# A change to a kernel

A Trainium2 kernel in raw Bass for eight cores. Each change is traced through the code before it is run; then its result is given, and at the end why.

## The inputs

From the reference program:

~~~python
kernel_name = 'mk_xattn_ffn_d4_seqx_r8_328d9b'
~~~

The reference program's inputs, by name, type and shape, before any split over the cores:

~~~text
x: float32 [32, 64, 128]
ctx_1024: float32 [32, 64, 128]
mask_BxS2_if0: int32 [32, 64]
L0_xattn_Wq: float32 [128, 128]
L0_xattn_bq: float32 [128]
L0_xattn_Wk: float32 [128, 128]
L0_xattn_bk: float32 [128]
L0_xattn_Wv: float32 [128, 128]
L0_xattn_bv: float32 [128]
L0_xattn_Wo: float32 [128, 128]
L0_xattn_bo: float32 [128]
L0_ffn_U1: float32 [128, 32]
L0_ffn_V1: float32 [32, 512]
L0_ffn_b1: float32 [512]
L0_ffn_U2: float32 [512, 32]
L0_ffn_V2: float32 [32, 128]
L0_ffn_b2: float32 [128]
L1_xattn_W_ih: float32 [512, 256]
L1_xattn_W_hh: float32 [512, 128]
L1_xattn_b_ih: float32 [512]
L1_xattn_b_hh: float32 [512]
L1_xattn_Wq: float32 [128, 128]
L1_xattn_Wout: float32 [128, 256]
L1_xattn_b_out: float32 [128]
L1_ffn_up: float32 [8, 256, 128]
L1_ffn_gate: float32 [8, 256, 128]
L1_ffn_down: float32 [8, 128, 256]
L1_ffn_router: float32 [8, 128]
L1_ffn_w_up_s: float32 [256, 128]
L1_ffn_w_gate_s: float32 [256, 128]
L1_ffn_w_down_s: float32 [128, 256]
L2_xattn_igate_kernel: float32 [384, 4]
L2_xattn_igate_bias: float32 [4]
L2_xattn_fgate_kernel: float32 [384, 4]
L2_xattn_fgate_bias: float32 [4]
L2_xattn_outnorm_scale: float32 [128]
L2_ffn_w1: float32 [512, 128]
L2_ffn_conv_w: float32 [512, 1, 3]
L2_ffn_conv_b: float32 [512]
L2_ffn_w2: float32 [128, 512]
L3_xattn_Wk: float32 [128, 128]
L3_xattn_bk: float32 [128]
L3_xattn_Wv: float32 [128, 128]
L3_xattn_bv: float32 [128]
L3_xattn_Wq: float32 [128, 128]
L3_xattn_bq: float32 [128]
L3_xattn_Woff: float32 [80, 128]
L3_xattn_boff: float32 [80]
L3_xattn_Wo: float32 [128, 128]
L3_xattn_bo: float32 [128]
L3_ffn_Wr: float32 [128, 8]
L3_ffn_rb: float32 [8]
L3_ffn_W1: float32 [8, 128, 256]
L3_ffn_W2: float32 [8, 256, 128]
L3_ffn_W3: float32 [8, 128, 256]
L3_ffn_Ws1: float32 [128, 256]
L3_ffn_Ws2: float32 [256, 128]
L3_ffn_Ws3: float32 [128, 256]
~~~

## The kernel

This version passes the check below. Parts that the changes do not touch are left out, as marked.

~~~python
import numpy as np
import concourse.bass as bass
import concourse.mybir as mybir
from concourse.bass_utils import run_bass_kernel_spmd
from contextlib import ExitStack
F32 = mybir.dt.float32
BF16 = mybir.dt.bfloat16
I32 = mybir.dt.int32
ALU = mybir.AluOpType
ACT = mybir.ActivationFunctionType
AX = mybir.AxisListType
NCORES = 8
B_ALL, T, D = 32, 64, 128
B = B_ALL // NCORES
TOK = B * T
LN_EPS, HEAD_EPS = 1e-5, 1e-6
GE = "sem-ge"
MAGIC = 1.5 * 2.0 ** 23
BIG = 1e30
SPLIT = T // 2
# ... lines 21 to 23 left out
NB = B * SPLIT
E, HID = 8, 256
KH = HID // 128
FF, RANK = 512, 32
FB = FF // 128
R, DR = 16, 8
GRP = T // 4
NH, DH = 4, 32
HEADS, HD, NK = 16, 8, 5
HH = HEADS // 2
PTS = HEADS * NK
PAIRS = B // 2
def spread(ap, axis, n):
    shape = list(ap.shape)
    return ap.unsqueeze(axis).broadcast_to(shape[:axis] + [n] + shape[axis:])
def cut(i, n):
    return slice(i * n, i * n + n)
# ... lines 41 to 62 left out
def build(nc, w, mask, out):
    ctx = ExitStack()
    with ctx:
        def sb(name, shape, dt=F32):
            return ctx.enter_context(nc.sbuf_tensor(name, shape, dt))
        def sem(name):
            return ctx.enter_context(nc.semaphore(name))
        ps = ctx.enter_context(nc.psum_tensor("ps", [128, 8, 512], F32))
        v, loaded = {}, {}
        tiles = {}
        for pack, parts in PACKS.items():
            tiles[pack] = sb("pack_" + pack, [128, sum(c for _, _, c in parts)])
            loaded[pack] = sem("loaded_" + pack)
# ... lines 76 to 80 left out
        mask_loaded = sem("mask_loaded")
        out_stored = sem("out_stored")
# ... lines 83 to 85 left out
        x = v["x"]
        x_bt = x.rearrange("p (b t) -> p b t", b=B)
        cT = v["cT"]
        ident = v["ident"]
# ... lines 90 to 98 stand in the diff
            counts["v"] += 1
            ins.then_inc(v_step, 1)
        def end(ins):
            return ins.wait_op(v_step, counts["v"], GE)
        def step(ins):
            begin(end(ins))
        def pstep(pool, ins):
            counts["p"] += 1
            ins.then_inc(p_step, 1)
            pool.wait_ge(p_step, counts["p"])
        LNB = 3
        ln_q, ln_r = sb("ln_q", [128, TOK]), sb("ln_r", [128, TOK])
# ... lines 111 to 120 stand in the diff
            yield h + 1
            nc.scalar.activation(ln_r[:, 0:cols], ps[:, LNB, 256:256 + cols], ACT.Sqrt, bias=eps[:, :]).wait_op(ln_var, n + 1, GE).then_inc(ln_std, 1)
        def ln_vector(dve, n, cols, dst):
            begin(nc.vector.reciprocal(ln_r[:, 0:cols], ln_r[:, 0:cols]).wait_op(ln_std, n + 1, GE))
            shape = list(dst.shape)
            c, r = ps[:, LNB, 0:cols], ln_r[:, 0:cols]
            if len(shape) == 3:
                c, r = [a.rearrange("p (a b) -> p a b", a=shape[1]) for a in (c, r)]
            end(nc.vector.tensor_tensor(dst, c, r, ALU.mult)).then_inc(ln_done, 1)
        def drain(work):
            for _ in work:
                pass
        HAT = NK * HH * T
# ... lines 134 to 153 left out
        STEPS = 4 * 4
# ... lines 155 to 162 left out
        (a1_proj_ready, a1_proj_copied, a1_scored, a1_vt_ready, a1_v_copied, a1_max_ready, a1_shifted, a1_exp_ready, a1_rcp_ready,
         a1_prob_ready, a1_turned, a1_pt_copied, a1_attended, a1_o_copied, a1_out_ready, a1_sum_ready) = [sem("a1_" + s) for s in (
             "proj_ready", "proj_copied", "scored", "vt_ready", "v_copied", "max_ready", "shifted", "exp_ready", "rcp_ready",
             "prob_ready", "turned", "pt_copied", "attended", "o_copied", "out_ready", "sum_ready")]
        v8_zeroed, a1_rest_ready, a1_rest_copied = sem("v8_zeroed"), sem("a1_rest_ready"), sem("a1_rest_copied")
        def a1_project_rows(bank, m, rows, t0, t1):
            src = xn if m == A1_Q else cT
# ... lines 170 to 247 left out
        def a1_values(dve, h):
            if h >= 1:
                dve.wait_ge(a1_attended, h)
            for r in range(2):
                half = slice(64 * r, 64 * r + 64)
                src = ps[half, A1_VT, 0:256].rearrange("p (g j d) -> p j g d", g=2, j=4)[:, :, :, 0:DR]
                dst = a1_v8[half, :, r, 0:DR].rearrange("p (j g) d -> p j g d", g=2)
                nc.vector.tensor_copy(dst, src).wait_op(a1_vt_ready, h + 1, GE).then_inc(a1_v_copied, 1)
# ... lines 256 to 258 left out
        def a1_add(dve, part):
            r = ROUNDS[part]
            y = ps[:, A1_OUT, 0:64 * len(r)].rearrange("p (h j x) -> p j h x", j=B, x=STEPS)
            xs = x.rearrange("p (j h x) -> p j h x", j=B, x=STEPS)[:, :, r.start:r.stop, :]
            dve.wait_ge(a1_out_ready, part + 1)
            for j in range(B):
                ins = nc.vector.scalar_tensor_tensor(xs[:, j], y[:, j], v["bo"], xs[:, j], ALU.add, ALU.add)
# ... lines 266 to 269 left out
            end(ins).then_inc(x_done, 1)
# ... lines 271 to 273 left out
        def a1_copy_probs(act, h):
            if h >= 1:
                act.wait_ge(a1_attended, h)
            nc.scalar.copy(a1_pt[:, :, :].rearrange("p a b -> p (a b)"), ps[:, A1_P, :]).wait_op(a1_turned, h + 1, GE).then_inc(a1_pt_copied, 1)
        def a1_copy_attended(act, h):
            act.wait_ge(a1_attended, h + 1)
            for g in range(4):
                for r in range(2):
                    src = ps[32 * r:32 * r + 32, A1_AV, :].rearrange("p (n k g t) -> p n k g t", n=8, k=4, g=4)[:, :, :, g, :]
                    dst = a1_o[32 * g:32 * g + 32, :, cut(h, 64)].rearrange("p k (n q t) -> p q n k t", q=2, t=4)[:, r, :, :, :]
                    nc.scalar.copy(dst, src).then_inc(a1_o_copied, 1)
        def a1_zero_gpsimd(pool):
            nc.gpsimd.memset(a1_v8[:, :, :, :], 0.0).then_inc(v8_zeroed, 1)
        def a1_normalise(engine, h):
            engine.tensor_tensor(a1_e[:, :, :], a1_e[:, :, :], spread(a1_rcp[:, :], 2, 64), ALU.mult).wait_op(a1_rcp_ready, h + 1, GE).then_inc(a1_prob_ready, 1)
        f2_p, f2_h, f2_q = early(TOK)[0:RANK], early(FB, TOK), early(TOK)[0:RANK]
        f2_p_ready, f2_p_copied, f2_h_ready, f2_gelu_ready, f2_q_ready, f2_q_copied, f2_out_ready = [sem("f2_" + s) for s in (
            "p_ready", "p_copied", "h_ready", "gelu_ready", "q_ready", "q_copied", "out_ready")]
        def f2_tensor(pe, at, part):
# ... lines 293 to 296 left out
            nc.tensor.matmul(ps[0:RANK, 7, 0:n].rearrange("p (b t) -> p b t", b=B), v["u1"], xn_bt[:, :, t0:t1], start=True,
                             stop=True).wait_op(ln_done, 2 * part + 2, GE).then_inc(f2_p_ready, 1)
# ... lines 299 to 311 left out
        def f2_vector(dve, at, part):
# ... lines 313 to 320 left out
            xs = x_bt[:, :, t0:t1]
            nc.vector.scalar_tensor_tensor(xs, ps[:, 3, 256:256 + n].rearrange("p (b t) -> p b t", b=B), v["b2"], xs, ALU.add,
                                           ALU.add).wait_op(f2_out_ready, part + 1, GE).then_inc(x_done, 1)
        def f2_scalar(act, at, part):
# ... lines 325 to 328 left out
            for k in range(FB):
                nc.scalar.activation(f2_h[:, k, 0:n], ps[:, 3 + k, 0:n], ACT.Gelu_apprx_tanh,
                                     bias=v["b1"][:, k:k + 1]).wait_op(f2_h_ready, FB * part + k + 1, GE).then_inc(f2_gelu_ready, 1)
        ROUND = 5
        FIRST_ROUND = (0, 2)
        def early_tensor(pe, part):
# ... lines 335 to 365 left out
            for which in (1, 2):
                yield at + 1
                pe.wait_ge(x_done, done(part, which))
# ... lines 369 to 450 left out
        (l_setup, l_scaled, l_pre_ready, l_pre_copied, l_gates_ready, l_tanh_ready, l_uv_ready, l_cell_ready, l_ct_ready, l_tc_ready, l_h_ready, l_scored, l_hp_ready,
         l_max_ready, l_exp_ready, l_pt_ready, l_sum_ready, l_rcp_ready, l_ctx_ready, l_y_ready, l_yt_ready, l_attn_ready, l_hp_copied, l_zeroed) = [sem("l_" + s) for s in (
             "setup", "scaled", "pre_ready", "pre_copied", "gates_ready", "tanh_ready", "uv_ready", "cell_ready", "ct_ready", "tc_ready", "h_ready", "scored", "hp_ready",
             "max_ready", "exp_ready", "pt_ready", "sum_ready", "rcp_ready", "ctx_ready", "y_ready", "yt_ready", "attn_ready", "hp_copied", "zeroed")]
        l_o_ready = sem("l_o_ready")
# ... lines 456 to 483 left out
        def l_pre_tensor(pe):
            have(pe, "lstm")
            nc.tensor.matmul(ps[:, SC, 0:TOK], v["l_wq"], cT, start=True, stop=True).then_inc(l_pre_ready, 1)
# ... lines 487 to 497 left out
            nc.tensor.matmul(ps[:, SC, L_TOTAL:L_TOTAL + 1], v["mean"], l_pone[:, :], start=True, stop=True)
        l_pone = sb("l_pone", [128, 1])
        def l_pre_vector(dve):
            nc.vector.memset(l_pone[:, :], 1.0).then_inc(l_zeroed, 1)
            nc.vector.tensor_scalar(l_cq[:, :], ps[:, SC, 0:TOK], 0.5, None, ALU.mult).wait_op(l_pre_ready, 1, GE).then_inc(l_pre_copied, 1)
# ... lines 503 to 516 left out
        def l_fill(count):
            for _ in range(count):
                nc.tensor.matmul(ps[:, SC, 128:128 + FILL], l_fill16[:, 0:128], l_fill16[:, 0:FILL], start=True, stop=True)
# ... lines 520 to 564 left out
        def l_step_vector(dve, t, meanwhile):
# ... lines 566 to 568 left out
            begin(nc.vector.transpose(l_ot[:, :], l_tt[:, 3, :]).wait_op(l_o_ready, t + 1, GE))
# ... lines 570 to 579 left out
            nc.vector.scalar_tensor_tensor(l_y[:, :], ctxt[t % 2], l_rcp[:, :], l_hp[:, :], ALU.mult, ALU.add).wait_op(l_ctx_ready, t + 1, GE).then_inc(l_y_ready, 1)
            nc.vector.transpose(l_yt[:, :], l_y[:, :]).wait_op(l_y_ready, t + 1, GE).then_inc(l_yt_ready, 1)
            meanwhile(3 * t + 2)
        def l_step_scalar(act, t, meanwhile):
# ... lines 584 to 587 left out
            nc.scalar.activation(l_p[:, :], score, ACT.Exp, bias=l_nmax[:, :], accum_out=l_sum[:, :]).wait_op(l_max_ready, t + 1, GE).then_inc(l_exp_ready, 1)
# ... lines 589 to 591 left out
        GATE_BANK, UP_BANK, MIX_OUT = (4, 5), 6, 7
# ... lines 593 to 601 left out
        (mx_routed, mx_weights, mx_turned, mx_wrow_ready, mx_spread, mx_xw_ready, mx_gate_ready, mx_up_ready, mx_tanh_ready, mx_product, mx_hid_ready,
         mx_down, mx_picked) = [sem("mx_" + s) for s in ("routed", "weights", "turned", "wrow_ready", "spread", "xw_ready", "gate_ready", "up_ready", "tanh_ready",
                                                         "product", "hid_ready", "down", "picked")]
        ROUTE = 4
        LN_MIX8 = ln_index(2, 0)
        ITEMS = [E] + list(range(E))
# ... lines 608 to 610 left out
        m_shifted, m_exp_ready = sem("m_shifted"), sem("m_exp_ready")
        def mx_picks_gpsimd(pool):
            pick3 = mx_pick[PICK_PARTS]
            pstep(pool, nc.gpsimd.tensor_copy(mx_ident[:, :], ident))
            nc.gpsimd.tensor_copy(mx_pick[1][:, :, :], spread(ident[0:E, 0:E], 2, 128)).then_inc(mx_picked, 1)
            rows = PICK_PARTS * E
            pstep(pool, nc.gpsimd.tensor_copy(pick3[:, :, :], spread(ident[0:rows, 0:E], 2, 128)))
            for part in range(1, PICK_PARTS):
                pstep(pool, nc.gpsimd.tensor_tensor(pick3[:, :, :], pick3[:, :, :], spread(ident[0:rows, cut(part, E)], 2, 128), ALU.add))
            nc.gpsimd.engine_nop().then_inc(mx_picked, 1)
        def mx_sizes(c, second):
            if second:
# ... lines 623 to 633 stand in the diff
            s = "2" if second else "1"
            have(pe, "moe" + s)
            pe.wait_ge(mx_picked, 2)
            nln = LN_MIX8 if second else ln_index(c, 0)
            pe.wait_ge(ln_done, nln + 1)
            for i in range(tiles_):
                mm = nc.tensor.matmul(ps[0:size, LNB, cut(i, E)], mx_xn[:, cut(i, size)], v["router" + s], start=True, stop=True)
            mm.then_inc(mx_routed, 1)
            def weight(kind, e, k):
                if e == E:
# ... lines 644 to 649 stand in the diff
                                          start=True, stop=True)
# ... lines 651 to 656 stand in the diff
                nc.tensor.matmul(ps[:, spread_bank[e % ahead], 0:cols], mx_pick[parts][:, e, :], mx_wrow[0:parts * E, 0:cols],
                                 start=True, stop=True).then_inc(mx_spread, 1)
            def down(i):
                e = ITEMS[i]
                for k in range(KH):
                    mm = nc.tensor.matmul(ps[:, MIX_OUT, 0:cols], weight("down", e, k), mx_hid[i % 2][:, cut(k, cols)],
                                          start=i == 0 and k == 0, stop=i == len(ITEMS) - 1 and k == KH - 1)
# ... lines 664 to 692 left out
                elif i >= 2:
                    down(i - 1)
            yield q + len(ITEMS) + 1
# ... lines 696 to 702 stand in the diff
            have(dve, "moe" + s)
            nln = LN_MIX8 if second else ln_index(c, 0)
            dve.wait_ge(ln_done, nln + 1)
            def weigh(i):
                e = ITEMS[i]
# ... lines 708 to 714 left out
            def product(i):
# ... lines 716 to 721 left out
                nc.vector.tensor_tensor(mx_hid[i % 2][:, 0:KH * cols], th, ps[:, up_bank[i % ahead], 0:KH * cols], ALU.mult).wait_op(mx_up_ready, 9 * n + i + 1, GE).then_inc(mx_hid_ready, 1)
# ... lines 723 to 733 left out
            nc.vector.tensor_copy(mx_wrow[0:parts * E, 0:cols], ps[0:parts * E, LNB, 64:64 + cols]).then_inc(mx_wrow_ready, 1)
# ... lines 735 to 746 left out
            xs = x_bt[:, :, r0:r1]
            nc.vector.tensor_tensor(xs, ps[:, MIX_OUT, 0:cols].rearrange("p (b t) -> p b t", b=B), xs, ALU.add).then_inc(x_done, 1)
        def mx_scalar(act, h, c, second):
# ... lines 750 to 752 left out
            for i in range(len(ITEMS)):
# ... lines 754 to 758 left out
                if i == 0 and second:
                    yield h + ROUTE - 2
                    nc.scalar.activation(m_l[0:size, :, 0:tiles_], m_l[0:size, :, 0:tiles_], ACT.Exp).wait_op(m_shifted, 1, GE).then_inc(m_exp_ready, 1)
# ... lines 762 to 767 left out
        def m4_route(h, dve, logits, tiles_, size, n):
# ... lines 769 to 771 left out
            end(first_best(dve, here(m_logits), m_best[0:size, 0:tiles_], mx_wtok[0:size, 0:tiles_, 0:E], here(m_cand), tiles_, size)).then_inc(mx_weights, 1)
            yield h
        def m8_route(h, dve, logits, tiles_, size, n):
# ... lines 775 to 786 left out
            end(nc.vector.tensor_tensor(l, l, spread(best, 1, 2), ALU.subtract)).then_inc(m_shifted, 1)
            yield h + ROUTE - 2
            begin(nc.vector.tensor_tensor(best, l[:, 0, :], l[:, 1, :], ALU.add).wait_op(m_exp_ready, 1, GE))
# ... lines 790 to 801 left out
            end(ins).then_inc(mx_weights, 1)
# ... lines 803 to 813 left out
        (l5_set, l5_gates, l5_gcopied, l5_abs, l5_logf_ready, l5_run, l5_gf, l5_rows, l5_nm_ready, l5_qk, l5_mb, l5_fmb, l5_log, l5_d, l5_c, l5_sums, l5_en_ready,
         l5_abs_ready, l5_h_ready) = [sem("l5_" + s) for s in ("set", "gates", "gcopied", "abs", "logf_ready", "run", "gf", "rows", "nm_ready", "qk", "mb", "fmb", "log",
                                                               "d", "c", "sums", "en_ready", "abs_ready", "h_ready")]
        gw = v["gw"].rearrange("p (k n) -> p k n", k=3)
        l5_pre = sem("l5_pre")
        def l5_setup_gpsimd(pool):
# ... lines 820 to 823 left out
            for i in range(PAIRS):
                nc.gpsimd.tensor_tensor(l5_k[:, i], spread(cT[:, cut(i, KEYS)], 1, NH), spread(v["heads"], 2, KEYS), ALU.mult).then_inc(l5_set, 1)
# ... lines 826 to 832 left out
        def l5_pre_vector(dve):
            have(dve, "mid")
            src = ps[:, 5, 0:PAIRS * 2 * NH].rearrange("p (i n) -> p i n", i=PAIRS)
            begin(nc.vector.tensor_tensor(l5_gpre[:, :, :], src, spread(v["gb"], 1, PAIRS), ALU.add).wait_op(l5_pre, 1, GE))
        SCORES = (2, 1, 1, 4)
        def l5_tensor(pe, h0, c):
            a0, a1 = RANGE_A[c]
            nq = 2 * (a1 - a0)
            pe.wait_ge(ln_done, ln_index(c, 1) + 1)
# ... lines 842 to 844 left out
            heads = iter([(i, h) for i in range(PAIRS) for h in range(NH)])
# ... lines 846 to 875 left out
            nc.tensor.matmul(ps[:, LNB, 0:PAIRS * nq].rearrange("p (b t) -> p b t", b=B), v["pick32"], fm_bt[:, :, a0:a1], start=True, stop=True).then_inc(l5_fmb, 1)
# ... lines 877 to 884 left out
        def l5_vector(dve, h0, c):
# ... lines 886 to 899 left out
            begin(nc.vector.tensor_tensor_scan(l5_nm[:, :], v["reset"], ps[0:NH, LNB, 0:TOK], -BIG, ALU.add, ALU.max).wait_op(l5_rows, c + 1, GE))
            step(nc.vector.tensor_tensor(l5_fm[:, :], ps[0:NH, LNB, TOK:2 * TOK], l5_nm[:, :], ALU.add))
            end(nc.vector.tensor_scalar(l5_nm[:, :], l5_nm[:, :], -1.0, None, ALU.mult)).then_inc(l5_nm_ready, 1)
            causal = v["causal"].rearrange("p (b t) -> p b t", b=2)[:, :, a0:a1]
            for i in range(PAIRS):
                e = l5_e[i][:, :, 0:nq]
                yield h0 + 4 + i
                begin(nc.vector.tensor_tensor(e, ps[:, 6 + i, 0:NH * nq].rearrange("p (h s) -> p h s", h=NH), spread(l5_g[:, i, :], 2, nq), ALU.add).wait_op(l5_mb, 2 * c + i + 1, GE))
                end(nc.vector.tensor_tensor(e.rearrange("p h (b t) -> p h b t", b=2), e.rearrange("p h (b t) -> p h b t", b=2), spread(causal, 1, NH), ALU.min)).then_inc(l5_log, 1)
# ... lines 909 to 920 left out
            end(nc.vector.tensor_tensor(l5_h[:, 0:cols], ps[:, 6, 0:cols], n, ALU.mult)).then_inc(l5_h_ready, 1)
        def l5_scalar(act, h0, c):
# ... lines 923 to 930 left out
            nc.scalar.activation(fa, fa, ACT.Ln, bias=1.0).wait_op(l5_abs, 3 * c + 2, GE).then_inc(l5_abs, 1)
# ... lines 932 to 935 left out
            nc.scalar.activation(l5_en[:, 0:cols], ps[:, LNB, 0:cols], ACT.Exp, scale=-1.0).wait_op(l5_fmb, c + 1, GE).then_inc(l5_en_ready, 1)
# ... lines 937 to 939 left out
        def l5_add_vector(dve, c):
            a0, a1 = RANGE_A[c]
            xs = x_bt[:, :, a0:a1]
            nc.vector.scalar_tensor_tensor(xs, hn[:, 0:B * (a1 - a0)].rearrange("p (b t) -> p b t", b=B), v["scale"], xs, ALU.mult, ALU.add).wait_op(ln_done, ln_index(c, 2) + 1, GE).then_inc(x_done, 1)
# ... lines 944 to 953 left out
        (b6_wstep, b6_wsum, b6_w_ready, b6_padded, b6_x_turned, b6_xq_ready, b6_xq_turned, b6_xqt_ready, b6_up, b6_u_ready, b6_mid, b6_conv, b6_tanh, b6_silu,
         b6_h_turned, b6_hq_ready, b6_hq_turned, b6_hqt_ready, b6_out) = [sem("b6_" + s) for s in (
# ... lines 956 to 968 left out
        def b6_weights(dve, at):
            begin(nc.vector.tensor_scalar(b6_mean[:, :], ps[:, 7, 500:502], 1.0 / (D * FF), 1e-5, ALU.mult, ALU.max).wait_op(b6_wsum, 1, GE))
            step(nc.vector.reciprocal(b6_wscale[:, :], b6_mean[:, :]))
            for k in range(2):
# ... lines 973 to 977 left out
                end(nc.vector.tensor_scalar(b6_w[k], b6_w[k], -1.0, b6_mean[:, k:k + 1], ALU.max, ALU.mult)).then_inc(b6_w_ready, 1)
        def quantise(c, turned, m, dst, src, size, groups, least, back):
            amax, scale, worth = [t[m][0:size, 0:groups] for t in (b6_amax, b6_scale, b6_back)]
            begin(nc.vector.tensor_reduce(amax, src, AX.X, ALU.max, apply_absolute_value=True).wait_op(turned, c + 1, GE))
# ... lines 982 to 991 left out
        def b6_tensor(pe, h, c):
# ... lines 993 to 995 left out
            pe.wait_ge(ln_done, ln_index(c, 3) + 1)
# ... lines 997 to 1025 left out
        def b6_vector(dve, h6, c):
# ... lines 1027 to 1030 left out
            src = ps[0:size, 4, 0:PAIRS * D].rearrange("p (i d) -> p i d", i=PAIRS)
            quantise(c, b6_x_turned, 0, b6_xq[0:size], src, size, PAIRS, 1e-5, 1.0).then_inc(b6_xq_ready, 1)
            for k in range(FB):
# ... lines 1034 to 1036 left out
                begin(nc.vector.scalar_tensor_tensor(y, b6_u[:, k, :, r0:r1], taps[:, k, 0:1], y, ALU.mult, ALU.add).wait_op(b6_mid, FB * c + k + 1, GE))
                end(nc.vector.scalar_tensor_tensor(y, b6_u[:, k, :, r0 + 2:r1 + 2], taps[:, k, 2:3], y, ALU.mult, ALU.add)).then_inc(b6_conv, 1)
# ... lines 1039 to 1044 left out
            xs = x_bt[:, :, r0:r1]
            nc.vector.tensor_tensor(xs, ps[:, 6, 0:NB].rearrange("p (b t) -> p b t", b=B), xs, ALU.add).wait_op(b6_out, c + 1, GE).then_inc(x_done, 1)
        def b6_scalar(act, h, c):
# ... lines 1048 to 1051 left out
            nc.scalar.copy(b6_xqt[:, 0:cols], ps[:, 5, 0:cols]).wait_op(b6_xq_turned, c + 1, GE).then_inc(b6_xqt_ready, 1)
            yield h + 2
            act.wait_ge(b6_padded, 1)
            for k in range(FB):
                nc.scalar.copy(b6_u[:, k, :, a0 + 1:a1 + 1], ps[:, 6 + k // 2, cut(k % 2, cols)].rearrange("p (b t) -> p b t", b=B)).wait_op(b6_up, FB * c + 2 * (k // 2) + 2, GE).then_inc(b6_u_ready, 1)
            yield h + 3
            for k in range(FB):
                nc.scalar.activation(b6_h[:, k, :].rearrange("p (b t) -> p b t", b=B), b6_u[:, k, :, r0 + 1:r1 + 1], ACT.Identity,
                                     scale=taps[:, k, 1:2], bias=v["cb"][:, k:k + 1]).wait_op(b6_u_ready, FB * c + k + 1, GE).then_inc(b6_mid, 1)
# ... lines 1061 to 1063 left out
            nc.scalar.copy(b6_hqt[:, :], ps[:, 5, :]).wait_op(b6_hq_turned, c + 1, GE).then_inc(b6_hqt_ready, 1)
        d7_xn = sb("d7_xn", [128, NB])
        d7_q = sb("d7_q", [128, NB])
# ... lines 1067 to 1069 left out
        d7_vb = sb("d7_vb", [128, B, 4, 2, 32])
# ... lines 1071 to 1073 left out
        d7_hat = [shared[:, cut(k, HAT)].rearrange("p (n m) -> p n m", m=T) for k in range(2)]
        d7_prod = shared[:, cut(2, HAT)].rearrange("p (n m) -> p n m", m=T)
        d7_at = [sb(f"d7_at{k}", [128, 4 * NB]) for k in range(2)]
        d7_ctx = sb("d7_ctx", [128, NB])
        d7_sc, d7_mx, d7_sum, d7_rcp = [[sb(f"d7_{k}{i}", [128, n]) for i in range(2)] for k, n in (("sc", NK * HH), ("mx", HH), ("sum", HH), ("rcp", HH))]
        (d7_kv, d7_kt_ready, d7_vr_ready, d7_kb_ready, d7_vb_ready, d7_len_ready, d7_qp, d7_q_ready, d7_off, d7_ix_ready, d7_scored, d7_first_hat, d7_share, d7_abs, d7_hat_ready, d7_prod_ready,
         d7_shift, d7_exp, d7_att, d7_w, d7_w_last, d7_summed, d7_at_copied, d7_attended, d7_ctx_copied, d7_out) = [sem("d7_" + s) for s in (
             "kv", "kt_ready", "vr_ready", "kb_ready", "vb_ready", "len_ready", "qp", "q_ready", "off", "ix_ready", "scored", "first_hat", "share", "abs", "hat_ready", "prod_ready",
# ... lines 1082 to 1087 stand in the diff
                yield at + 1 + b // 2
                for dup in range(2):
                    mm = nc.tensor.matmul(ps[64 * dup:64 * dup + 64, LNB, cut(b, D)], cT[:, cut(b, T)], v["v_w"], start=True, stop=True)
            mm.then_inc(d7_kv, 1)
        def d7_pre_vector(dve, at):
            nc.vector.tensor_scalar(d7_kt[:, :], ps[:, 4, 0:TOK], v["k_b"], None, ALU.add).wait_op(d7_kv, 1, GE).then_inc(d7_kt_ready, 1)
            yield at + 2
            nc.vector.tensor_tensor(d7_vr[:, :, :], ps[:, LNB, :].rearrange("p (b d) -> p b d", b=B), spread(v["v_b"], 1, B), ALU.add).wait_op(d7_kv, 2, GE).then_inc(d7_vr_ready, 1)
            begin(nc.vector.tensor_copy(d7_maskf[:, :], mask_rows[:, :]).wait_op(mask_loaded, 16, GE))
# ... lines 1097 to 1099 left out
        def d7_setup_gpsimd(pool):
            pool.wait_ge(d7_kt_ready, 1)
            for b in range(B):
                nc.gpsimd.tensor_tensor(d7_kb[:, b], spread(d7_kt[:, cut(b, T)], 1, 4), spread(v["kmask"], 2, T), ALU.mult).then_inc(d7_kb_ready, 1)
            pool.wait_ge(d7_vr_ready, 1)
            vmask = v["vmask"].rearrange("p (j h) -> p j h", j=2)
            for b in range(B):
                for jj in range(2):
# ... lines 1108 to 1123 stand in the diff
            def attend(hh):
                pe.wait_ge(d7_at_copied, 2 * c + hh + 1)
                for b in range(B):
                    for jj in range(2):
# ... lines 1128 to 1135 stand in the diff
                    yield h + W_AT + 4 * hh + turn
                    if pr % 2 == 0:
                        if c == hh == 1 and pr == 2:
                            pe.wait_ge(d7_w_last, 1)
                        else:
# ... lines 1141 to 1147 stand in the diff
                    attend(hh)
            if c == 1:
# ... lines 1150 to 1156 stand in the diff
            return engine.tensor_tensor(d7_hat[hh][:, :, :].rearrange("p (k h) m -> p k h m", k=NK)[:, first:end, :, :], spread(points, 3, T),
                                        spread(spread(v["keys"], 1, HH), 1, end - first), ALU.subtract)
        def weigh_points(engine, hh, part):
            some = slice(HH // 2 * part, HH // 2 * part + HH // 2)
            hat = d7_hat[hh][:, :, :].rearrange("p (k h) m -> p k h m", k=NK)[:, :, some, :]
            return engine.tensor_tensor(hat, hat, spread(d7_sc[hh][:, :].rearrange("p (k h) -> p k h", k=NK)[:, :, some], 3, T), ALU.mult)
        def d7_vector(dve, h, c):
# ... lines 1164 to 1170 stand in the diff
            step(nc.vector.tensor_scalar(y, y, MAGIC, length, ALU.subtract, ALU.mult))
            step(nc.vector.tensor_tensor(r, ix, y, ALU.subtract))
            yield h + 2
# ... lines 1174 to 1178 left out
            end(nc.vector.tensor_scalar(ix, r, 0.5, None, ALU.mult)).then_inc(d7_ix_ready, 1)
            dve.wait_ge(d7_ix_ready, c + 1)
            if c == 1:
                dve.wait_ge(d7_summed, 1)
# ... lines 1183 to 1185 left out
                end(nc.vector.tensor_scalar(hat, hat, 1.0, 0.0, ALU.add, ALU.max)).then_inc(d7_first_hat, 1)
            def product(hh, g):
                q, (first, end) = 4 * c + 2 * hh + g, POINTS[g]
                some = slice(HH * first, HH * end)
                if g == 0:
                    dve.wait_ge(d7_scored, c + 1)
# ... lines 1192 to 1198 stand in the diff
                some = slice(HH * first, HH * end)
                begin(nc.vector.tensor_reduce(d7_sc[hh][:, some], d7_prod[:, some, :], AX.X, ALU.add).wait_op(d7_prod_ready, q + 1, GE))
            def shift(hh):
                sc = d7_sc[hh][:, :].rearrange("p (k h) -> p k h", k=NK)
                step(nc.vector.tensor_reduce(d7_mx[hh][:, :], d7_sc[hh][:, :].rearrange("p (k h) -> p h k", k=NK), AX.X, ALU.max))
                end(nc.vector.tensor_tensor(sc, sc, spread(d7_mx[hh][:, :], 1, NK), ALU.subtract)).then_inc(d7_shift, 1)
            def softmax(hh):
                u = 2 * c + hh
                sc = d7_sc[hh][:, :].rearrange("p (k h) -> p k h", k=NK)
                begin(nc.vector.tensor_reduce(d7_sum[hh][:, :], d7_sc[hh][:, :].rearrange("p (k h) -> p h k", k=NK), AX.X, ALU.add).wait_op(d7_exp, u + 1, GE))
                step(nc.vector.reciprocal(d7_rcp[hh][:, :], d7_sum[hh][:, :]))
                end(nc.vector.scalar_tensor_tensor(sc, sc, 0.5, spread(d7_rcp[hh][:, :], 1, NK), ALU.mult, ALU.mult)).then_inc(d7_att, 1)
# ... lines 1211 to 1225 left out
            if c == 1:
                dve.wait_ge(d7_att, 2 * c + 2)
                weigh_points(nc.vector, 1, 1).then_inc(d7_w_last, 1)
            yield h + W_AT + 9
# ... lines 1230 to 1239 stand in the diff
                    buffer = d7_hat[hh][:, HH * first:HH * end, :].rearrange("p a b -> p (a b)")
                    if q == 4:
                        continue
                    yield h + 4 + 4 * hh + 2 * g
                    act.wait_ge(d7_share, q + 1 - c)
                    nc.scalar.activation(buffer, buffer, ACT.Abs).then_inc(d7_abs, 1)
                    yield h + 5 + 4 * hh + 2 * g
                    nc.scalar.activation(buffer, buffer, ACT.Relu, scale=-1.0, bias=1.0).wait_op(d7_abs, q + 1 - c, GE).then_inc(d7_hat_ready, 1)
                if hh == 1:
                    for k in range(2):
                        yield h + 11 + 4 * k
                        nc.scalar.activation(d7_sc[k][:, :], d7_sc[k][:, :], ACT.Exp, scale=0.5 * HD ** -0.5).wait_op(d7_shift, 2 * c + k + 1, GE).then_inc(d7_exp, 1)
# ... lines 1252 to 1260 stand in the diff
                if c == 1:
                    pool.wait_ge(d7_summed, hh + 1)
                for g in range(1 if c == 1 and hh == 0 else 0, 2):
                    distances(nc.gpsimd, hh, g).then_inc(d7_share, 1)
            for hh in range(2):
                pool.wait_ge(d7_att, 2 * c + hh + 1)
                for part in range(1 if c == hh == 1 else 2):
                    weigh_points(nc.gpsimd, hh, part).then_inc(d7_w, 1)
# ... lines 1269 to 1278 stand in the diff
            for _ in range(units):
                SLOTS.append(next(s for s in range(SLOTS[-1] + 1, SLOTS[-1] + 4) if s % 3 in thirds))
        def later_tensor(pe, c):
            a0, a1, na = width(c, False)
            r0, r1, _ = width(c, True)
            def norm(stage, which, src, cols, *weights):
                yield AT[stage]
                if which == 2:
                    pe.wait_ge(l5_h_ready, c + 1)
                else:
                    pe.wait_ge(x_done, done(c, (3, 4, None, 5, 6)[which]))
                yield from ln_tensor(pe, AT[stage], ln_index(c, which), src, cols, *weights)
            yield from norm("norm4", 0, x_bt[:, :, a0:a1], na)
            yield AT["mix4"]
            yield from mx_tensor(pe, AT["mix4"], c, False)
            yield from norm("norm5", 1, x_bt[:, :, a0:a1], na)
            yield AT["lstm5"]
            yield from l5_tensor(pe, AT["lstm5"], c)
            yield from norm("heads5", 2, l5_h[:, 0:na], na, "headcentre", "headmean")
            yield from norm("norm6", 3, x_bt[:, :, a0:a1], na)
# ... lines 1299 to 1306 stand in the diff
                yield AT[stage] + 1
                ln_vector(dve, ln_index(c, which), cols, dst)
            yield 0
            dve.wait_ge(l_attn_ready, a1)
            xs = x_bt[:, :, a0:a1]
            nc.vector.tensor_tensor(xs, xs, l_attn[:, a0:a1, :].rearrange("p t b -> p b t"), ALU.add).then_inc(x_done, 1)
            yield from norm("norm4", 0, na, mx_xn[:, 0:na])
            yield from mx_vector(dve, AT["mix4"], c, False, m4_route)
            yield from norm("norm5", 1, na, l5_xn_bt[:, :, a0:a1])
            yield from l5_vector(dve, AT["lstm5"], c)
            yield from norm("heads5", 2, na, hn[:, 0:na])
            l5_add_vector(dve, c)
# ... lines 1319 to 1325 stand in the diff
            yield from mx_scalar(act, AT["mix4"], c, False)
            yield from ln_scalar(act, AT["norm5"], ln_index(c, 1), na, eps_ln)
            yield from l5_scalar(act, AT["lstm5"], c)
            yield from ln_scalar(act, AT["heads5"], ln_index(c, 2), na, eps_head)
# ... lines 1330 to 1339 stand in the diff
            ln_vector(dve, LN_MIX8, TOK, mx_xn[:, :])
            yield from mx_vector(dve, AT["route8"], 1, True, m8_route)
        def last_scalar(act):
            yield from ln_scalar(act, AT["norm8"], LN_MIX8, TOK, eps_ln)
            yield from mx_scalar(act, AT["route8"], 1, True)
# ... lines 1345 to 1360 left out
            yield from b6_weights(dve, PREPARE + 6)
        BESIDE = 3 * RANGE_A[0][1]
        def early_slot(unit):
# ... lines 1364 to 1369 stand in the diff
                    for unit in work:
                        yield slots(unit)
            whole = all_of()
            due = [next(whole)]
            def meanwhile(third):
                while due[0] <= third:
# ... lines 1376 to 1381 left out
        def _(sp):
# ... lines 1383 to 1394 left out
            sp.wait_ge(x_done, MIXED)
# ... lines 1396 to 1398 left out
        def _(pool):
# ... lines 1400 to 1410 left out
        def _(pe):
            have(pe, "first")
            drain(ln_tensor(pe, 0, 0, x, TOK))
            have(pe, "attn")
            a1_project(pe, A1_ORDER.index(A1_K))
            pe.wait_ge(ln_done, 1)
            a1_project(pe, A1_ORDER.index(A1_Q))
            drain(early_tensor(pe, 0))
# ... lines 1419 to 1421 left out
            pe.wait_ge(ln_done, 3)
            l_gates_x(0).then_inc(l_gates_ready, 1)
            rest, meanwhile, pending = in_thirds((early_tensor(pe, 1), early_slot), (prepare_tensor(pe), early_slot), (later_tensor(pe, 0), later_slot))
            for t in range(T):
                if t + 1 == RANGE_0[1][0]:
# ... lines 1427 to 1433 stand in the diff
            nc.vector.memset(eps_ln[:, :], LN_EPS).then_inc(consts_ready, 1)
            nc.vector.memset(eps_head[:, :], HEAD_EPS).then_inc(consts_ready, 1)
            ln_vector(dve, 0, TOK, xn[:, :])
            have(dve, "attn")
            for m in (A1_K, A1_Q):
                a1_copy_projected(dve, A1_ORDER.index(m))
            drain(early_vector(dve, 0))
            rest, meanwhile, _ = in_thirds((early_vector(dve, 1), early_slot), (prepare_vector(dve), early_slot), (later_vector(dve, 0), later_slot))
# ... lines 1442 to 1448 stand in the diff
            act.wait_ge(consts_ready, 2)
            drain(ln_scalar(act, 0, 0, TOK, eps_ln))
            drain(early_scalar(act, 0))
            rest, meanwhile, _ = in_thirds((early_scalar(act, 1), early_slot), (later_scalar(act, 0), later_slot))
# ... lines 1453 to 1459 stand in the diff
    head = np.kron(np.eye(NH, dtype=np.float32), np.ones((DH, DH), np.float32))
    tri = np.kron(np.eye(2, dtype=np.float32), np.triu(np.ones((T, T), np.float32)))
    rowmask = np.ones((2, 4, 32), np.float32)
# ... lines 1463 to 1491 left out
def laid_out(a):
    col = lambda n: a[n].reshape(-1, 128).T
# ... lines 1494 to 1545 left out
    at = 0
    for name, rows, columns in parts:
# ... lines 1548 to 1562 left out
    for core in range(NCORES):
# ... lines 1564 to 1575 left out
~~~

## The check

Each version is built for the chip and then run in the instruction-level simulator with its race detector on. The run must end, and the outputs must be finite and agree with the reference within bounds. A version can fail by a data race, a semaphore race, a deadlock, NaN or inf, wrong values, a read of memory that it has not written, or a refusal by the build. The simulator fills memory that was never written with NaN and refuses most reads of bytes that still belong to an earlier tile. The race detector takes semaphore waits and drains, with what follows from them, as order. Queue order serves between TensorE's matmuls and transposes, except in the row-tile case below; on another engine it does not order a compute instruction's write after an earlier compute instruction's read, whatever the distance. It also counts as data races, when nothing orders them, two engines on one PSUM bank and 32-partition quadrant, reads included; two matmuls from different row tiles of one tiling mode into one bank and quadrant; and two Pool instructions in which different Q7 cores both read or both write the same 16 partitions, the cores being counted from each operand's start partition. A wait on an engine's compute instruction covers its earlier compute instructions. Most reads of SBUF or PSUM bytes last written under another tensor's name are refused, padding included.

## Change 1, to the kernel above

~~~diff
--- before.py
+++ after.py
@@ -90,9 +90,9 @@
         eps_ln, eps_head = sb("eps_ln", [128, 1]), sb("eps_head", [128, 1])
         consts_ready = sem("consts_ready")
         x_done = sem("x_done")
-        MIXED = 4 + 5 * 2 + 1
+        MIXED = 4 + 4 * 2 + 1
         def done(c, stage):
-            return 2 * c + stage if stage < 3 else 4 + 5 * c + stage - 2
+            return 2 * c + stage if stage < 3 else 4 + 4 * c + stage - 2
         v_step, p_step = sem("v_step"), sem("p_step")
         counts = {"v": 0, "p": 0}
         def begin(ins):
@@ -111,10 +111,16 @@
         ln_centred, ln_squared, ln_var, ln_std, ln_done = [sem("ln_" + s) for s in ("centred", "squared", "var", "std", "done")]
         def ln_index(c, which):
             return 5 + 5 * c + which
-        def ln_tensor(pe, h, n, src, cols, centre="centre", mean="mean"):
+        def ln_tensor(pe, h, n, src, cols, centre="centre", mean="mean", alone=False):
             nc.tensor.matmul(ps[:, LNB, 0:cols], v[centre], src, start=True, stop=True).then_inc(ln_centred, 1)
             yield h + 1
+            if alone:
+                l_fill(1)
             nc.tensor.matmul(ps[:, LNB, 256:256 + cols], v[mean], ln_q[:, 0:cols], start=True, stop=True).wait_op(ln_squared, n + 1, GE).then_inc(ln_var, 1)
+            if alone:
+                l_fill(3)
+                pe.wait_ge(ln_std, n + 1)
+                l_fill(5)
         def ln_scalar(act, h, n, cols, eps):
             yield h
             nc.scalar.activation(ln_q[:, 0:cols], ps[:, LNB, 0:cols], ACT.Square).wait_op(ln_centred, n + 1, GE).then_inc(ln_squared, 1)
@@ -623,11 +629,11 @@
                 return PAIRS, NB, 2
             a0, a1 = RANGE_A[c]
             return PAIRS, 2 * (a1 - a0), c
-        def mx_banks(c):
-            return ((UP_BANK,), (LNB,)) if c == 0 else ((UP_BANK, 0), (LNB, 1))
+        def mx_banks(second):
+            return ((UP_BANK, 0), (LNB, 1)) if second else ((UP_BANK,), (LNB,))
         def mx_tensor(pe, h, c, second):
             tiles_, size, n = mx_sizes(c, second)
-            up_bank, spread_bank = mx_banks(c)
+            up_bank, spread_bank = mx_banks(second)
             ahead = len(up_bank)
             cols = tiles_ * size
             parts = PICK_PARTS if second else 1
@@ -644,6 +650,10 @@
                     return v[kind + s + "s"][:, cut(k, 128)]
                 return v[kind + s][:, HID * e + 128 * k:HID * e + 128 * k + 128]
             def turn():
+                if second and c == 1:
+                    l_fill(6)
+                    pe.wait_ge(m_shifted, 1)
+                    l_fill(4)
                 pe.wait_ge(mx_weights, n + 1)
                 for i in range(tiles_):
                     mm = nc.tensor.matmul(ps[0:parts * E, LNB, 64 + size * i:64 + size * i + size], mx_wtok[0:size, i, 0:parts * E], mx_ident[0:size, 0:size],
@@ -651,6 +661,8 @@
                 mm.then_inc(mx_turned, 1)
             def spread_weight(e):
                 if e == 0:
+                    if second and c == 1:
+                        l_fill(2)
                     pe.wait_ge(mx_wrow_ready, n + 1)
                 if e >= ahead:
                     pe.wait_ge(mx_xw_ready, 9 * n + 2 + e - ahead)
@@ -696,7 +708,7 @@
             down(len(ITEMS) - 1)
         def mx_vector(dve, h, c, second, route):
             tiles_, size, n = mx_sizes(c, second)
-            up_bank, spread_bank = mx_banks(c)
+            up_bank, spread_bank = mx_banks(second)
             ahead = len(up_bank)
             cols = tiles_ * size
             s = "2" if second else "1"
@@ -1082,6 +1094,8 @@
              "shift", "exp", "att", "w", "w_last", "summed", "at_copied", "attended", "ctx_copied", "out")]
         POINTS = [(0, 2), (2, NK)]
         W_AT = 13
+        D7_MISC, D7_Q, D7_OFF, D7_CTX, D7_OUT = 2, 0, 128, 256, 384
+        d7_added = sem("d7_added")
         def d7_pre_tensor(pe, at):
             nc.tensor.matmul(ps[:, 4, 0:TOK], v["k_w"], cT, start=True, stop=True).then_inc(d7_kv, 1)
             for b in range(B):
@@ -1108,16 +1122,18 @@
                     nc.gpsimd.tensor_tensor(d7_vb[:, b, :, jj, :].rearrange("p x (h d) -> p x h d", h=4), d7_vr[:, b, :].rearrange("p (x h d) -> p x h d", x=4, h=4),
                                             spread(spread(vmask[:, jj, :], 1, 4), 3, HD), ALU.mult).then_inc(d7_vb_ready, 1)
         def d7_tensor(pe, h, c):
-            nc.tensor.matmul(ps[:, LNB, 0:NB], v["q_w"], d7_xn[:, :], start=True, stop=True).wait_op(ln_done, ln_index(c, 4) + 1, GE).then_inc(d7_qp, 1)
+            if c == 0:
+                pe.wait_ge(l_y_ready, T)
+            nc.tensor.matmul(ps[:, D7_MISC, D7_Q:D7_Q + NB], v["q_w"], d7_xn[:, :], start=True, stop=True).wait_op(ln_done, ln_index(c, 4) + 1, GE).then_inc(d7_qp, 1)
             yield h + 1
-            nc.tensor.matmul(ps[:, LNB, 256:256 + PTS], d7_q[:, :], v["off_w"], start=True, stop=True).wait_op(d7_q_ready, c + 1, GE).then_inc(d7_off, 1)
+            nc.tensor.matmul(ps[:, D7_MISC, D7_OFF:D7_OFF + PTS], d7_q[:, :], v["off_w"], start=True, stop=True).wait_op(d7_q_ready, c + 1, GE).then_inc(d7_off, 1)
             pe.wait_ge(d7_kb_ready, B)
             for turn in range(B):
                 yield h + 1 + turn
                 for xx in range(4):
                     b = (xx + turn) % B
                     part = slice(32 * xx, 32 * xx + 32)
-                    mm = nc.tensor.matmul(ps[32 * b:32 * b + 32, 4 + xx, 0:4 * T], d7_q[part, cut(b, SPLIT)],
+                    mm = nc.tensor.matmul(ps[32 * b:32 * b + 32, xx // 2, cut(xx % 2, 4 * T)], d7_q[part, cut(b, SPLIT)],
                                           d7_kb[part, b, :, :].rearrange("p a b -> p (a b)"), start=True, stop=True)
             mm.then_inc(d7_scored, 1)
             pe.wait_ge(d7_vb_ready, 2 * B)
@@ -1128,8 +1144,11 @@
                         for y in range(2):
                             xx = 2 * hh + y
                             col = NB * (2 * y + jj) + SPLIT * b
-                            mm = nc.tensor.matmul(ps[32 * xx:32 * xx + 32, 5, cut(b, SPLIT)], d7_vb[:, b, xx, jj, :], d7_at[hh][:, col:col + SPLIT], start=jj == 0, stop=jj == 1)
+                            mm = nc.tensor.matmul(ps[32 * xx:32 * xx + 32, D7_MISC, D7_CTX + SPLIT * b:D7_CTX + SPLIT * b + SPLIT], d7_vb[:, b, xx, jj, :], d7_at[hh][:, col:col + SPLIT], start=jj == 0, stop=jj == 1)
                 mm.then_inc(d7_attended, 1)
+            if c == 1:
+                pe.wait_ge(d7_att, 2 * c + 1)
+                l_fill(14)
             for hh in range(2):
                 u = 2 * c + hh
                 for turn, pr in enumerate((2, 3, 0, 1) if c == hh == 1 else range(4)):
@@ -1141,7 +1160,7 @@
                             pe.wait_ge(d7_w, min(2 * u + pr // 2 + 1, 7))
                     for k in range(NK):
                         at = HH * k + 2 * pr
-                        mm = nc.tensor.matmul(ps[:, 4 + 2 * hh, cut(pr, NB)], d7_hat[hh][:, at:at + 2, :].rearrange("p a b -> p (a b)"), ident, start=k == 0, stop=k == NK - 1)
+                        mm = nc.tensor.matmul(ps[:, hh, cut(pr, NB)], d7_hat[hh][:, at:at + 2, :].rearrange("p a b -> p (a b)"), ident, start=k == 0, stop=k == NK - 1)
                 mm.then_inc(d7_summed, 1)
                 if c == 0:
                     yield h + W_AT + 4 + 4 * hh
@@ -1150,7 +1169,7 @@
                 attend(0)
                 attend(1)
             yield h + W_AT + 9
-            nc.tensor.matmul(ps[:, 7, 0:NB], v["o_w"], d7_ctx[:, :], start=True, stop=True).wait_op(d7_ctx_copied, c + 1, GE).then_inc(d7_out, 1)
+            nc.tensor.matmul(ps[:, D7_MISC, D7_OUT:D7_OUT + NB], v["o_w"], d7_ctx[:, :], start=True, stop=True).wait_op(d7_ctx_copied, c + 1, GE).then_inc(d7_out, 1)
         def distances(engine, hh, g):
             first, end = POINTS[g]
             points = d7_ix[:, NK * HH * hh:NK * HH * hh + NK * HH].rearrange("p (h k) -> p k h", k=NK)[:, first:end, :]
@@ -1164,7 +1183,7 @@
             yield h + 1
             ix, y, r = d7_ix[:, :], d7_y[:, :], d7_r[:, :]
             length, inverse = d7_len[:, :], d7_linv[:, :]
-            begin(nc.vector.tensor_tensor(ix, ps[:, LNB, 256:256 + PTS], v["off_b"], ALU.add).wait_op(d7_off, c + 1, GE))
+            begin(nc.vector.tensor_tensor(ix, ps[:, D7_MISC, D7_OFF:D7_OFF + PTS], v["off_b"], ALU.add).wait_op(d7_off, c + 1, GE))
             step(nc.vector.tensor_tensor(ix, ix, v["ref"], ALU.add))
             step(nc.vector.tensor_scalar(ix, ix, v["loc"][:, c:c + 1], None, ALU.add))
             step(nc.vector.tensor_scalar(y, ix, inverse, MAGIC, ALU.mult, ALU.add))
@@ -1192,7 +1211,7 @@
                 ready, count = (d7_first_hat, 1) if q == 4 else (d7_hat_ready, q + 1 - c)
                 nc.vector.tensor_tensor(d7_prod[:, some, :].rearrange("p (k x h) m -> p k x (h m)", k=end - first, x=2),
                                         d7_hat[hh][:, some, :].rearrange("p (k x h) m -> p k x (h m)", k=end - first, x=2),
-                                        spread(ps[:, 4 + 2 * hh:6 + 2 * hh, 0:4 * T], 1, end - first),
+                                        spread(ps[:, hh, :].rearrange("p (x m) -> p x m", x=2), 1, end - first),
                                         ALU.mult).wait_op(ready, count, GE).then_inc(d7_prod_ready, 1)
             def total(hh, g):
                 q, (first, end) = 4 * c + 2 * hh + g, POINTS[g]
@@ -1230,10 +1249,10 @@
             dve.wait_ge(d7_out, c + 1)
             r0, r1 = RANGE_B[c]
             xs = x_bt[:, :, r0:r1]
-            nc.vector.scalar_tensor_tensor(xs, ps[:, 7, 0:NB].rearrange("p (b t) -> p b t", b=B), v["o_b"], xs, ALU.add, ALU.add).then_inc(x_done, 1)
+            nc.vector.scalar_tensor_tensor(xs, ps[:, D7_MISC, D7_OUT:D7_OUT + NB].rearrange("p (b t) -> p b t", b=B), v["o_b"], xs, ALU.add, ALU.add).then_inc(d7_added, 1)
         def d7_scalar(act, h, c):
             yield h
-            nc.scalar.activation(d7_q[:, :], ps[:, LNB, 0:NB], ACT.Identity, bias=v["q_b"]).wait_op(d7_qp, c + 1, GE).then_inc(d7_q_ready, 1)
+            nc.scalar.activation(d7_q[:, :], ps[:, D7_MISC, D7_Q:D7_Q + NB], ACT.Identity, bias=v["q_b"]).wait_op(d7_qp, c + 1, GE).then_inc(d7_q_ready, 1)
             for hh in range(2):
                 for g, (first, end) in enumerate(POINTS):
                     q = 4 * c + 2 * hh + g
@@ -1252,9 +1271,9 @@
             for hh in range(2):
                 u = 2 * c + hh
                 yield h + W_AT + 3 + 4 * hh
-                nc.scalar.copy(d7_at[hh][:, :], ps[:, 4 + 2 * hh, :]).wait_op(d7_summed, u + 1, GE).then_inc(d7_at_copied, 1)
+                nc.scalar.copy(d7_at[hh][:, :], ps[:, hh, :]).wait_op(d7_summed, u + 1, GE).then_inc(d7_at_copied, 1)
             yield h + W_AT + 8
-            nc.scalar.copy(d7_ctx[:, :], ps[:, 5, 0:NB]).wait_op(d7_attended, 2 * c + 2, GE).then_inc(d7_ctx_copied, 1)
+            nc.scalar.copy(d7_ctx[:, :], ps[:, D7_MISC, D7_CTX:D7_CTX + NB]).wait_op(d7_attended, 2 * c + 2, GE).then_inc(d7_ctx_copied, 1)
         def d7_gpsimd(pool, c):
             pool.wait_ge(d7_ix_ready, c + 1)
             for hh in range(2):
@@ -1269,10 +1288,10 @@
         def width(c, second):
             r0, r1 = (RANGE_B if second else RANGE_A)[c]
             return r0, r1, B * (r1 - r0)
-        ALL, WIDE = (0, 1, 2), (0, 2)
+        ALL, WIDE, LAST = (0, 1, 2), (0, 2), (2,)
         NORM, AT = 2, {}
         SLOTS = [0]
-        for stage, units, thirds in (("norm4", NORM, ALL), ("mix4", len(ITEMS) + 3, WIDE), ("norm5", NORM, ALL), ("lstm5", 8, ALL), ("heads5", NORM, ALL),
+        for stage, units, thirds in (("norm4", NORM, ALL), ("mix4", len(ITEMS) + 3, LAST), ("norm5", NORM, ALL), ("lstm5", 8, LAST), ("heads5", NORM, ALL),
                                      ("norm6", NORM, ALL), ("ffn6", 9, WIDE), ("norm7", NORM, ALL), ("attn7", W_AT + 10, ALL), ("norm8", NORM, ALL),
                                      ("route8", ROUTE, ALL), ("mix8", len(ITEMS) + 2, WIDE)):
             AT[stage] = len(SLOTS)
@@ -1299,8 +1318,6 @@
             yield AT["ffn6"]
             yield from b6_tensor(pe, AT["ffn6"], c)
             yield from norm("norm7", 4, x_bt[:, :, r0:r1], NB)
-            yield AT["attn7"]
-            yield from d7_tensor(pe, AT["attn7"], c)
         def later_vector(dve, c):
             a0, a1, na = width(c, False)
             def norm(stage, which, cols, dst):
@@ -1319,7 +1336,6 @@
             yield from norm("norm6", 3, na, b6_xn[:, 0:na])
             yield from b6_vector(dve, AT["ffn6"], c)
             yield from norm("norm7", 4, NB, d7_xn[:, :])
-            yield from d7_vector(dve, AT["attn7"], c)
         def later_scalar(act, c):
             _, _, na = width(c, False)
             yield from ln_scalar(act, AT["norm4"], ln_index(c, 0), na, eps_ln)
@@ -1330,10 +1346,14 @@
             yield from ln_scalar(act, AT["norm6"], ln_index(c, 3), na, eps_ln)
             yield from b6_scalar(act, AT["ffn6"], c)
             yield from ln_scalar(act, AT["norm7"], ln_index(c, 4), NB, eps_ln)
-            yield from d7_scalar(act, AT["attn7"], c)
+        def sampled_tensor(pe, c):
+            yield AT["attn7"]
+            yield from d7_tensor(pe, AT["attn7"], c)
         def last_tensor(pe):
-            pe.wait_ge(x_done, done(1, 7))
-            yield from ln_tensor(pe, AT["norm8"], LN_MIX8, x, TOK)
+            yield AT["norm8"]
+            pe.wait_ge(x_done, done(1, 6))
+            pe.wait_ge(d7_added, 2)
+            yield from ln_tensor(pe, AT["norm8"], LN_MIX8, x, TOK, alone=True)
             yield from mx_tensor(pe, AT["route8"], 1, True)
         def last_vector(dve):
             yield AT["norm8"] + 1
@@ -1364,6 +1384,16 @@
             return 3 * (unit // 2) + WIDE[unit % 2]
         def later_slot(unit):
             return SLOTS[unit] + BESIDE
+        def sampled_slot(unit):
+            return 5 * (unit - AT["attn7"]) + 1
+        def beside_slot(unit):
+            return 3 * unit
+        def side_by_side(*works):
+            heads = [(slots, work, next(work, None)) for work, slots in works]
+            while any(unit is not None for _, _, unit in heads):
+                k = min((n for n in range(len(heads)) if heads[n][2] is not None), key=lambda n: heads[n][0](heads[n][2]))
+                slots, work, _ = heads[k]
+                heads[k] = (slots, work, next(work, None))
         def in_thirds(*works):
             def all_of():
                 for work, slots in works:
@@ -1427,7 +1457,8 @@
                     pe.wait_ge(ln_done, 5)
                 l_step_tensor(pe, t, meanwhile, pending)
             drain(rest)
-            drain(later_tensor(pe, 1))
+            side_by_side((sampled_tensor(pe, 0), sampled_slot), (later_tensor(pe, 1), beside_slot))
+            drain(sampled_tensor(pe, 1))
             drain(last_tensor(pe))
         @block.vector
         def _(dve):
@@ -1442,7 +1473,8 @@
             for t in range(T):
                 l_step_vector(dve, t, meanwhile)
             drain(rest)
-            drain(later_vector(dve, 1))
+            side_by_side((d7_vector(dve, AT["attn7"], 0), sampled_slot), (later_vector(dve, 1), beside_slot))
+            drain(d7_vector(dve, AT["attn7"], 1))
             drain(last_vector(dve))
         @block.scalar
         def _(act):
@@ -1453,7 +1485,8 @@
             for t in range(T):
                 l_step_scalar(act, t, meanwhile)
             drain(rest)
-            drain(later_scalar(act, 1))
+            side_by_side((d7_scalar(act, AT["attn7"], 0), sampled_slot), (later_scalar(act, 1), beside_slot))
+            drain(d7_scalar(act, AT["attn7"], 1))
             drain(last_scalar(act))
 def constants():
     eye = np.eye(128, dtype=np.float32)
~~~

### Trace

1. Hunks in order.
- `MIXED`, `done`: x_done is planned at 4 increments per part, not 5.
- `ln_tensor`: `alone` adds `l_fill` matmuls into bank `SC` and a wait on ln_std.
- `mx_banks(second)`: banks 0 and 1 only in the final mix.
- `turn`, `spread_weight`: fills, plus a wait on m_shifted.
- d7 constants: `D7_MISC` = bank 2, columns 0, 128, 256, 384; new semaphore d7_added.
- `d7_tensor`: l_y_ready wait for c = 0; q and off go to bank 2; scores move from bank `4 + xx` to `xx // 2` with column half `xx % 2`; ctx to bank 2; `l_fill(14)`; transposes to bank hh; out to bank 2.
- `d7_vector`, `d7_scalar`: the matching reads; the x update now increments d7_added.
- `WIDE`→`LAST` slots for mix4 and lstm5.
- d7 leaves `later_*`; `sampled_tensor` is new; `last_tensor` has new waits.
- `side_by_side` interleaves d7(0) with later(1), then d7(1) runs, then the last stage.

2. x_done counts. The increments per part in `later` are: the attention add, the mix4 add, `l5_add_vector` and the b6 add, so 4. After 4 early ones, part 0 reaches 8 and part 1 reaches 12. `done(0, 3)` = 4+0+1 = 5, `done(0, 6)` = 8, `done(1, 3)` = 9, `done(1, 6)` = 12. The final mix takes it to 13 = `MIXED` = 4+8+1. The d7 adds arrive on d7_added at 1 and 2, and `pe.wait_ge(d7_added, 2)` takes both before norm8 reads x. The numbers agree.

3. Sizes. B = 4, T = 64, TOK = 256, NB = 128, PAIRS = 2, NK = 5, HH = 8, PTS = 80. Bank 2 holds q in 0:128, off in 128:208, ctx in 256:384 and out in 384:512. All fit in 512 columns. Each group there ends before the next reader, except ctx, whose jj = 0 and jj = 1 matmuls are adjacent per (b, y) and so stay paired even if `start` clears the bank's bits. Between jj = 0 and jj = 1 of one b, with y inner, the order is (jj0,y0), (jj0,y1), (jj1,y0), (jj1,y1). The y values land in different quadrants 32·xx, so a clear in one does not touch the other. This accumulation holds.

4. Does the score read match its new layout? The write goes to bank `xx // 2`, columns `cut(xx % 2, 256)`. The product reads `ps[:, hh, :].rearrange("p (x m) -> p x m", x=2)`, so hh = 0 reads xx = 0, 1 at columns 0:256 and 256:512. Values and shape match the old two-bank view.

5. Are the score matmuls legal next to one another? The lines:
`ps[32 * b:32 * b + 32, xx // 2, cut(xx % 2, 4 * T)], d7_q[part, cut(b, SPLIT)], d7_kb[part, b, :, :]`, with `part = slice(32 * xx, 32 * xx + 32)`.
K is 32 rows from partition 32·xx and M is 32 columns, so the tile position is (32·xx, 32·b): row tile xx, column tile b. Each matmul streams 256 columns. `b = (xx + turn) % B`.
Turn 0:
- xx 0, b 0: bank 0, quadrant 0.
- xx 1, b 1: bank 0, quadrant 1.
- xx 2, b 2: bank 1, quadrant 2.
- xx 3, b 3: bank 1, quadrant 3.

Within one turn the quadrants differ, so nothing meets.
Turn 1:
- xx 0, b 1: bank 0, quadrant 1.
- xx 1, b 2: bank 0, quadrant 2.
- xx 2, b 3: bank 1, quadrant 3.
- xx 3, b 0: bank 1, quadrant 0.

So turn 0's xx = 1 and turn 1's xx = 0 both write bank 0, quadrant 1, from row tiles 1 and 0. Likewise turn 0's xx = 3 and turn 1's xx = 2 share bank 1, quadrant 3.
Turn 2 repeats it: xx 0 with b 2 meets turn 1's xx 1 with b 2. Turn 3: xx 0 with b 3 meets turn 2's xx 1 with b 3.

6. Does anything order these pairs? Only `yield h + 1 + turn` stands between turns; no wait and no increment is on these matmuls except `mm.then_inc(d7_scored, 1)` after the last. Under d7(1), drained alone, turn 0's fourth matmul is followed directly by turn 1's first. The Trainium skill's PSUM page says that different row tiles may not access one bank at the same time, that software must synchronise them, and that in one bank and quadrant this raises the collision error at 4 or more fp32 columns. Disjoint columns do not help, since the rule goes by bank and quadrant. The check gives no queue order across row tiles of one tiling mode in one bank and quadrant. Before the change the bank was `4 + xx`, one per row tile, so no pair met. This is a data race on every schedule.

7. Could interleaved later(1) matmuls order them for d7(0)? They are whole-array matmuls on some turns, but the d7(1) pass has none, so the finding does not depend on this.

8. d7_xn reuse. norm7 of c = 1, part of the later(1) beside d7(0), writes `d7_xn`. `sampled_slot` of the first unit is 1, while later(1)'s first unit 1 gives 3, so the q matmul is issued before every later(1) matmul. The DVE write waits on ln_std, which follows ln_var from a later PE matmul, which covers the q matmul. Ordered.

9. Banks against later(1). Mix4 now takes only banks 4 to 7 and 3 in the printed lines; `mx_banks(False)` gives 6 and 3. The l5 banks in the printed lines are 3, 6 and 7. `SCORES = (2, 1, 1, 4)` sums to 8, the number of (i, h) heads, so it reads as counts. b6 uses 4 to 7. d7 uses 0, 1 and 2. No overlap is seen.

10. LSTM leftovers. Banks 0 to 2 belong to the LSTM; `pe.wait_ge(l_y_ready, T)` covers the last context read. `SC` is in left-out lines, so whether `l_fill(14)` meets a DVE or ACT read is undecided, as is any aliasing of `shared`.

11. Deadlock. The new `pe.wait_ge(ln_std, n + 1)` follows the var matmul that feeds it. `pe.wait_ge(m_shifted, 1)` follows the routed logits, which DVE consumes without PE. `d7_att` at 5 needs score, Pool and ACT work already fed. No cycle is seen.

12. Weighing. The certain fault is the score block: row tiles 2k and 2k+1 of neighbouring turns write one bank and quadrant with nothing between. Values would come out right under in-order execution, and no earlier failure was found in the printed lines. The forecast is a data race, reported at the d7 score matmuls.

Verdict before the run: it fails with a data race (chance of passing: 7 in 100).

### Result

The version failed with a data race.

~~~text
PsumBankConflict: PSUM bank conflict (core 0): PE WRITE(ps) and the earlier PE WRITE(ps) both use PSUM bank 0, partitions 96-127, and nothing orders them: the earlier instruction is PE instruction #3588 and engine PE is only synchronized with PE instructions through #3586. PSUM collision: two Tensor Engine matmuls from different row tiles (stationary operands at SBUF partitions 32 and 0, tiling mode 32x32) write the same PSUM bank quadrant (partitions 96-127 and 96-127) without ordering. The PE array runs different row tiles of one tiling mode concurrently; on trn2 this is NRT error 1004 (PSUM_COLLISION) at 4 or more fp32 columns per matmul and silently wrong sums at 1-2 columns.
Prior Instruction I-3973 :  PE Matmult out=[dt.float32@ps_set+393472:[[4096, 32], [1, 256]]] in=[dt.float32@d7_kb_set+33536:[[1024, 32], [1, 256]], dt.float32@d7_q_set+4192:[[128, 32], [1, 32]]] start_tensor_calc=True stop_tensor_calc=True tile_size=(32, 32) tile_position=(32, 96) 
Current Instruction I-3983 :  PE Matmult out=[dt.float32@ps_set+393216:[[4096, 32], [1, 256]]] in=[dt.float32@d7_kb_set+768:[[1024, 32], [1, 256]], dt.float32@d7_q_set+96:[[128, 32], [1, 32]]] start_tensor_calc=True stop_tensor_calc=True tile_size=(32, 32) tile_position=(0, 96) 
~~~

## Trying a fix

Step 5 found it, and step 6 that `d7_tensor` itself puts no wait between the turns. In the message, #3588 (I-3973) at position (32, 96) is turn 2's xx = 1, b = 3, while I-3983 at (0, 96) is turn 3's xx = 0, b = 3. A repair must order both row tiles of each bank through a semaphore.

~~~diff
--- before.py
+++ after.py
@@ -1097,4 +1097,5 @@
         D7_MISC, D7_Q, D7_OFF, D7_CTX, D7_OUT = 2, 0, 128, 256, 384
         d7_added = sem("d7_added")
+        d7_half_scored = sem("d7_half_scored")
         def d7_pre_tensor(pe, at):
             nc.tensor.matmul(ps[:, 4, 0:TOK], v["k_w"], cT, start=True, stop=True).then_inc(d7_kv, 1)
@@ -1131,6 +1132,10 @@
             for turn in range(B):
                 yield h + 1 + turn
-                for xx in range(4):
-                    b = (xx + turn) % B
+                if turn == 2:
+                    mm.then_inc(d7_half_scored, 1)
+                    pe.wait_ge(d7_half_scored, c + 1)
+                for k in range(4):
+                    xx = 2 * (k // 2) + turn // 2
+                    b = (k + 2 * (turn % 2)) % B
                     part = slice(32 * xx, 32 * xx + 32)
                     mm = nc.tensor.matmul(ps[32 * b:32 * b + 32, xx // 2, cut(xx % 2, 4 * T)], d7_q[part, cut(b, SPLIT)],
~~~

Turns 0 and 1 now issue only row tiles 0 and 2, to banks 0 and 1. Their last matmul raises d7_half_scored, and turns 2 and 3 issue row tiles 1 and 3 after that count, so every shared quadrant is ordered. All 16 pairs of xx and b occur once. One semaphore is added. What remains is a fault that the first one hid: aliasing of shared, or the bank of SC, both in left-out lines. Chance of passing: 77 in 100.

The patched version passed the check.

The pass confirms the cause. The patch cures the fault by completing row tiles 0 and 2 before 1 and 3 start. The four row tiles of a turn no longer overlap; two at a time still can. "A repair must order both row tiles of each bank through a semaphore" is too strong, since a bank for each row tile, as before the change, would also keep the row tiles apart. The forecast's doubts rest on left-out lines. The patched version was not run on a chip.

## Why change 1 failed

In one bank and 32-partition quadrant, matmuls from different row tiles of one tiling mode need completion order, and disjoint columns do not supply it. The rule stands in the PSUM page of the Trainium skill. Before the change, bank `4 + xx` kept each row tile in a bank of its own. On a chip, an overlap of 256 fp32 columns would raise error 1004 (not run).

The trace in hindsight. Steps 5 and 6 decided it, and step 5's list of pairs includes the reported one.

Four steps are false in part. Step 1 writes "`WIDE`→`LAST` slots for mix4 and lstm5"; lstm5 had `ALL` before, not `WIDE`. Step 3 says the jj matmuls "are adjacent per (b, y)"; with y innermost, the other y's matmul lies between them, in another quadrant, so its conclusion stands. Step 11 says "`d7_att` at 5"; for c = 1, `2 * c + 1` is 3. Step 9 says that the l5 banks in the printed lines are 3, 6 and 7; the printed `l5_pre_vector` also reads bank 5 (`ps[:, 5, 0:PAIRS * 2 * NH]`), which is still none of d7's banks 0 to 2. Its "d7 uses 0, 1 and 2" leaves out the preparation, where the printed `d7_pre_tensor` writes bank 4 and bank `LNB`.

Step 7 left open whether work issued beside d7(0) orders the pairs; the result shows that at least the reported pair is unordered. Step 9's reading of `SCORES` was a guess. Step 10's claim that banks 0 to 2 belong to the LSTM and step 11's claim about the logits rest on left-out lines. The pass of the patched version removes step 10's doubts about `SC` and `shared` for the simulator only.

To carry over. When outputs of matmuls from several row tiles of one tiling mode are packed into fewer PSUM banks, list (row tile, bank, quadrant) across all turns of the loop. Each meeting of two row tiles of one tiling mode in one bank and quadrant needs completion order between them, even at disjoint columns, unless they are kept apart, for example by separate banks or quadrants. A wait on the earlier matmul or on a later compute instruction of the same engine gives that order.
